# A change to a kernel

A Trainium2 kernel in Tile for eight cores. Each change is traced through the code before it is run; then its result is given, and at the end why.

## The inputs

From the reference program:

~~~python
kernel_name = 'mk_adaln_d1_jaxref_r8_cfa9b4'
~~~

The reference program's inputs, by name, type and shape, before any split over the cores:

~~~text
L0_attn_x: bfloat16 [16, 256, 128]
L0_attn_w_qkv: bfloat16 [128, 3072]
L0_attn_w_o: bfloat16 [1024, 128]
L0_attn_log_p: bfloat16 [16, 1, 1]
L0_attn_log_a: bfloat16 [16, 1, 1]
L0_attn_w1: bfloat16 [32, 32]
L0_attn_b1: bfloat16 [32]
L0_attn_w2: bfloat16 [32, 16]
L0_attn_b2: bfloat16 [16]
L0_ffn_gate_w: bfloat16 [8, 128]
L0_ffn_lb_bias: bfloat16 [8]
L0_ffn_expert_gate_w: bfloat16 [8, 64, 128]
L0_ffn_expert_up_w: bfloat16 [8, 64, 128]
L0_ffn_expert_down_w: bfloat16 [8, 128, 64]
L0_ffn_shared_gate_w: bfloat16 [128, 128]
L0_ffn_shared_up_w: bfloat16 [128, 128]
L0_ffn_shared_down_w: bfloat16 [128, 128]
L0_c: bfloat16 [16, 128]
L0_wmod: bfloat16 [128, 768]
~~~

## The kernel

This version passes the check below. Parts that the changes do not touch are left out, as marked.

~~~python
import ml_dtypes
import numpy as np
import concourse.bass as bass
from concourse import mybir
F32 = mybir.dt.float32
BF = mybir.dt.bfloat16
HF = mybir.dt.float16
A = mybir.ActivationFunctionType
OP = mybir.AluOpType
AX = mybir.AxisListType
PSUM = bass.MemoryType.PSUM
BIG = 1e30
def input_shard_spec():
    m = ("core_a", "core_b", "hbm")
    return {"L0_attn_x": (m, None, None), "L0_c": (m, None)}
def _tables():
    d = np.arange(64)
    inv = 1.0 / 10000.0 ** (np.arange(0, 64, 2, dtype=np.float32) / 64.0)
    ang = np.arange(256, dtype=np.float32)[None, :] * inv[d % 32][:, None].astype(np.float32)
    cos, sin = np.cos(ang), np.sin(ang)
    sin = np.where((d < 32)[:, None], -sin, sin)
    cos, sin = np.tile(cos, (2, 1)), np.tile(sin, (2, 1))
# ... lines 23 to 40 left out
    exn = np.where(np.arange(8)[:, None] == np.arange(512)[None, :] // 64, -BIG, 0.0)
    return cf, cg, cb.astype(np.float16), np.concatenate([exn, ex1], 1).astype(ml_dtypes.bfloat16)
def kernel(tc, ins, outs):
    nc = tc.nc
# ... lines 45 to 51 left out
    with (
        tc.tile_pool(name="one", bufs=1) as one,
        tc.tile_pool(name="two", bufs=2) as two,
        tc.tile_pool(name="dram", bufs=1, space=bass.MemoryType.DRAM) as dram,
        tc.tile_pool(name="pS", bufs=3, space=PSUM) as pS,
        tc.tile_pool(name="pH", bufs=3, space=PSUM) as pH,
        tc.tile_pool(name="pM", bufs=2, space=PSUM) as pM,
        tc.manual_schedule(engines={mybir.EngineType.Activation, mybir.EngineType.SP}),
    ):
        def misc(dt=F32, n=512):
            return pM.tile([128, n], dt, name="misc", tag="misc")
        def hbank():
            return pH.tile([128, 512], F32, name="hb", tag="hb")
        def sbank():
            return pS.tile([128, 512], F32, name="S", tag="S")
        nc.scalar.preload_act_table_set("natural_log_exp_and_others")
        xs = one.tile([128, 2, 2, 128], BF, name="xs")
        wqkv = one.tile([128, 3072], BF, name="wqkv")
        cT = one.tile([128, 2], BF, name="cT")
        wmod = one.tile([128, 768], BF, name="wmod")
        cbt = one.tile([128, cb_np.shape[1]], HF, name="cbt")
        cft = one.tile([128, cf_np.shape[1]], F32, name="cft")
        prm = one.tile([16, 3], BF, name="prm")
        w1a = one.tile([16, 32], BF, name="w1a")
        w1b = one.tile([16, 32], BF, name="w1b")
        w2 = one.tile([32, 16], BF, name="w2")
        b1t = one.tile([128, 32], BF, name="b1t")
        b1c = one.tile([32, 1], BF, name="b1c")
# ... lines 80 to 94 left out
        wo = one.tile([128, 8, 128], BF, name="wo")
        nc.sync.dma_start(out=b1c[:], in_=ins["L0_attn_b1"][:].unsqueeze(1))
        cgt = [one.tile([128, 259], F32, name=f"cg{i}", tag=f"T{15 - i}") for i in range(3)]
# ... lines 98 to 100 left out
        wg = one.tile([128, 5, 128], BF, name="wg")
        wu = one.tile([128, 5, 128], BF, name="wu")
        wd = one.tile([128, 8, 64], BF, name="wd")
        wds = one.tile([128, 128], BF, name="wds")
# ... lines 105 to 110 left out
        exn = one.tile([128, 1024], BF, name="exn")
        nc.gpsimd.memset(exn[:].bitcast(F32), 0.0)
        nc.sync.dma_start(out=exn[0:8, :], in_=exn_d[:, :])
        gw = one.tile([8, 128], BF, name="gw")
        nc.sync.dma_start(out=gw[:], in_=ins["L0_ffn_gate_w"][:, :])
        lb = one.tile([1, 8], BF, name="lb")
        nc.sync.dma_start(out=lb[:], in_=ins["L0_ffn_lb_bias"][:].unsqueeze(0))
        o = 0
        def cut(n):
            nonlocal o
            r = cbt[:, o:o + n]
            o += n
            return r
        ident, cosqh, coskh, sinq, sink = cut(128), cut(256), cut(256), cut(256), cut(256)
        e8, e4, f4, mask8, mask2, mask4 = cut(128), cut(128), cut(128), cut(8), cut(16), cut(4)
        dist8, future, dist4 = cft[:, 0:256], cft[:, 256:512], cft[:, 512:772]
        QZ = one.tile([128, 32, 4, 48], HF, name="QZ")
        QY = one.tile([128, 16, 8, 32], HF, name="QY")
        Kr = one.tile([128, 8, 2, 256], HF, name="Kr")
        Va = one.tile([128, 2, 2, 16, 65], HF, name="Va")
        NP = 3
        Pt = [one.tile([128, 2, 256], HF, name=f"Pt{i}") for i in range(NP)]
        identb = one.tile([128, 128], BF, name="identb")
        nc.vector.tensor_copy(identb[:], ident)
        eps = one.tile([128, 1], F32, name="eps")
        nc.vector.memset(eps[:], -0.5)
        def layernorm(src, dst, n, act=False):
            st = two.tile([128, n, 6], F32, name="st")
            mv = two.tile([128, n, 2], F32, name="mv")
            for i in range(n):
                nc.vector.bn_stats(st[:, i, :], src[:, i, :])
            for i in range(n):
                nc.vector.bn_aggr(mv[:, i, :], st[:, i, :])
            ve = two.tile([128, n], F32, name="ve")
            nc.vector.tensor_scalar(ve[:], mv[:, :, 1], 1e-5, None, OP.add)
            rs = two.tile([128, n], F32, name="rs")
            if act:
                nc.scalar.activation(rs[:], ve[:], A.Ln)
                nc.scalar.activation(rs[:], rs[:], A.Exp, scale=-0.5)
            else:
                nc.gpsimd.tensor_tensor(rs[:], ve[:], eps[:, 0:1].broadcast_to([128, n]), OP.pow)
            for i in range(n):
                nc.vector.tensor_scalar(dst[:, i, :], src[:, i, :], mv[:, i, 0:1], rs[:, i:i + 1], OP.subtract, OP.mult)
        ec = one.tile([128, 2], F32, name="ec")
# ... lines 155 to 157 left out
        sc = one.tile([128, 2], HF, name="sc")
        nc.vector.tensor_tensor(sc[:], ec[:], cT[:], OP.mult)
        xh = one.tile([128, 4, 128], HF, name="xh")
# ... lines 161 to 166 left out
        for q in range(2):
            nc.gpsimd.memset(QY[:, 8 * q:8 * q + 8].bitcast(F32), 0.0)
        pm = misc()
        for i, ch in enumerate((0, 1, 3, 4)):
            nc.tensor.matmul(pm[:, 2 * i:2 * i + 2], wmod[:, ch * 128:ch * 128 + 128], sc[:], start=True, stop=True)
        modT = one.tile([128, 4, 2], F32, name="modT")
# ... lines 173 to 176 left out
        wsw = one.tile([128, 2048], BF, name="wsw")
# ... lines 178 to 182 left out
        hT = one.tile([128, 2, 2, 128], HF, name="hT")
        px = misc(HF, 1024)
        for i in range(4):
            nc.tensor.transpose(px[:, i * 128:i * 128 + 128], xh[:, i, :], ident)
# ... lines 187 to 189 left out
        KF = one.tile([128, 256], F32, name="KF")
        KT4 = one.tile([128, 260], HF, name="KT4")
        W1S = one.tile([128, 2, 32, 4], HF, name="W1S")
        W2S = one.tile([128, 2, 16, 8], HF, name="W2S")
        W1K = one.tile([128, 32, 4], HF, name="W1K")
        KG = one.tile([128, 259], F32, name="KG")
        NX = 3
        XK = [one.tile([128, 4, 2, 256], HF, name=f"XK{i}") for i in range(NX)]
        W1C = one.tile([128, 32, 4], HF, name="W1C")
        W2C = one.tile([128, 16, 4], HF, name="W2C")
        b1p = one.tile([128, 1], F32, name="b1p")
        pp2 = one.tile([128, 3], F32, name="pp2")
        npc2 = one.tile([128, 1], F32, name="npc2")
        l4b = two.tile([128, 259], F32, name="l4b", tag="t1", bufs=4)
        def tables():
            pw = misc()
            nc.tensor.matmul(pw[:, 0:32], e8[0:16, :], w1a[:], start=True, stop=True)
            nc.tensor.matmul(pw[0:64, 32:64], e4[0:16, 0:64], w1b[:], start=True, stop=True, skip_group_check=True)
# ... lines 208 to 215 left out
            nc.vector.tensor_tensor(
                W1K[0:64], pw[0:64, 32:64].unsqueeze(2).broadcast_to([64, 32, 4]),
                mask4[0:64].unsqueeze(1).broadcast_to([64, 32, 4]), OP.mult)
            pe = misc()
            nc.tensor.matmul(pe[:, 0:3], e8[0:16, :], prm[:], start=True, stop=True)
            nc.tensor.matmul(pe[0:64, 3:6], e4[0:16, 0:64], prm[:], start=True, stop=True, skip_group_check=True)
            pp = one.tile([128, 6], F32, name="pp")
# ... lines 223 to 227 left out
            sp = one.tile([128, 6], F32, name="sp")
            sp2 = one.tile([128, 3], F32, name="sp2")
# ... lines 230 to 238 left out
            npc = one.tile([128, 6], F32, name="npc")
# ... lines 240 to 244 left out
            l4 = one.tile([128, 260], F32, name="l4")
# ... lines 246 to 254 left out
        def tables2():
            pw = misc()
            nc.tensor.matmul(pw[0:64, 0:32], e4[0:16, 0:64], w1b[:], start=True, stop=True, tile_position=(0, 0), skip_group_check=True)
            nc.tensor.matmul(pw[64:128, 0:32], e4[0:16, 0:64], w1a[:], start=True, stop=True, tile_position=(0, 64), skip_group_check=True)
            nc.tensor.matmul(pw[:, 64:80], f4[0:32, :], w2[:], start=True, stop=True, skip_group_check=True)
            nc.tensor.matmul(pw[:, 80:81], f4[0:32, :], b1c[:], start=True, stop=True, skip_group_check=True)
            pws = two.tile([128, 96], F32, name="pws", tag="t1", bufs=4)
# ... lines 262 to 273 left out
            k4 = two.tile([128, 259], HF, name="k4", tag="t1", bufs=4)
# ... lines 275 to 280 left out
            yield
        def warm(rhs=wqkv[:, 0:512], bank=hbank):
            nc.tensor.matmul(bank()[:, 0:512], ident, rhs, start=True, stop=True)
        rl = []
        def rope(blk, pair, isk, bank, pool2):
            csh = (coskh if isk else cosqh)[:, blk * 128:blk * 128 + 128]
            sn = (sink if isk else sinq)[:, blk * 128:blk * 128 + 128]
            r = two.tile([128, 2, 2, 2, 128], HF, name="r", bufs=4)
            rl.append(r)
            t1 = two.tile([128, 2, 2, 128], HF, name="t1", tag="t1", bufs=4)
            t2 = two.tile([128, 2, 2, 128], HF, name="t2", bufs=3)
            for s in range(2):
                pq = bank()
                cc = (8 if isk else 0) + 2 * pair + s
                rhs = hT[:, blk].rearrange("p b t -> p (b t)")
# ... lines 296 to 315 left out
        def vproj(blk, eng):
            for b in range(2):
                for s in range(2):
                    pv = misc()
                    nc.tensor.matmul(pv[:], hT[:, blk, b, :], wqkv[:, 2048 + 512 * s:2560 + 512 * s], start=True, stop=True)
                    dst, src = Va[:, blk, b, 8 * s:8 * s + 8, 0:64], pv.rearrange("p (h d) -> p h d", d=64)
                    if eng == "act" or (eng == "mix" and b == 0):
                        nc.scalar.activation(dst, src, A.Copy)
                    else:
                        nc.vector.tensor_copy(dst, src)
                    yield
        Ts, Sb, Xb, Gb, mxs = {}, {}, {}, {}, {}
        def tslot(u):
            i = u % 16
            return one.tile([128, 2, 16 * (i // 2 + 9)], F32, name=f"Tu{i}", tag=f"T{i}")
        def unit_a(g, act):
            n = 8 * (g + 1)
            S = sbank()
# ... lines 334 to 341 left out
            X = two.tile([128, 1024], HF, name="X", bufs=2)
            if act:
                nc.scalar.activation(X[:, 0:2 * n], S[:, 0:2 * n], A.Copy)
            else:
                nc.vector.tensor_copy(X[:, 0:2 * n], S[:, 0:2 * n])
            Sb[g], Xb[g] = S, X
        def unit_b(g):
            n = 8 * (g + 1)
            X = Xb.pop(g)
            G = two.tile([128, 4, 512], HF, name="G", bufs=2)
            for hf in range(2):
                H = hbank()
                m0 = (252 if hf == 0 else 248) - 8 * g
                nc.tensor.matmul(H[:, 0:2 * n], W1K[0:65].rearrange("p c r -> p (c r)"),
                                 KT4[0:65, m0:m0 + n].unsqueeze(1).broadcast_to([65, 2, n]), start=True, stop=False)
                nc.tensor.matmul(H[:, 0:2 * n], W1S[:, hf].rearrange("p c r -> p (c r)"), X[:, 0:2 * n], start=False, stop=True)
                nc.scalar.activation(G[:, hf, 0:2 * n], H[:, 0:2 * n], A.Gelu)
            Gb[g] = G
        def unit_c(g):
            n = 8 * (g + 1)
            S, G = Sb.pop(g), Gb.pop(g)
# ... lines 363 to 365 left out
            T = tslot(g)[:, :, 0:n]
            mx = one.tile([128, 2], F32, name=f"mx{g}")
# ... lines 368 to 374 left out
        def group_a(p, engines):
            n = 16 * (p + 1)
            X = two.tile([128, 1024], HF, name="X", bufs=2)[:, 0:4 * n].rearrange("p (k f) -> p k f", k=2)
            for kb in range(2):
                S = sbank()
                with tc.high_priority(offset=100):
                    for b in range(2):
                        for t in range(4):
                            nc.tensor.matmul(
                                S[32 * t:32 * t + 32, b * n:b * n + n], QY[:, 8 * b + p % 8, 4 * kb + t, :], Kr[:, 4 * kb + t, b, 0:n],
                                start=b == 0, stop=b == 1, tile_position=(0, 32 * t), skip_group_check=True)
                if engines[kb] == "act":
                    nc.scalar.activation(X[:, kb], S[:, 0:2 * n], A.Copy)
                else:
                    with tc.high_priority(offset=200):
                        nc.vector.tensor_copy(X[:, kb], S[:, 0:2 * n])
            D = Dr[p] = dram.tile([16, 16, 2, n], HF, name=f"D{p}")
            nc.sync.dma_start(out=D[:].rearrange("(k h) i b n -> (h i) k (b n)", k=2), in_=X)
        def group_r(p):
            n = 16 * (p + 1)
            D = Dr.pop(p)
            if not XRa:
                XRa.append(one.tile([128, 2, 2, 512], HF, name="XRa", tag="wsw"))
            m0 = 240 - 16 * p
            nc.sync.dma_start(out=XK[p % NX][64:128].rearrange("p q b m -> p (q b) m")[:, :, m0:m0 + n],
                              in_=D[:].rearrange("h (r q) b n -> (h r) (q b) n", q=4))
            XR = XRa[0][:, p % 2, :, 0:2 * n]
            src = D[:].rearrange("h (r z s) b n -> s (h r) z (b n)", z=2, s=2)
            for s_ in range(2):
                nc.sync.dma_start(out=XR[64 * s_:64 * s_ + 64], in_=src[s_])
        def group_u(p):
            n = 16 * (p + 1)
            XR = XRa[0][:, p % 2, :, 0:2 * n]
            for z in range(2):
                u = 2 * p + z
                T = Ts[u] = tslot(u)[:, :, 0:n]
                c0 = 242 - 16 * p - 2 * z
                nc.gpsimd.tensor_tensor(T, XR[:, z].rearrange("p (b n) -> p b n", b=2), KG[:, c0:c0 + n].unsqueeze(1).broadcast_to([128, 2, n]), OP.add)
        def group_b(p, q, heat):
            n = 16 * (p + 1)
            m0 = 240 - 16 * p
            if q == 0:
                Gb[p, 0] = two.tile([128, 4, 512], HF, name="G", bufs=2)
            H = hbank()
            if heat:
                nc.tensor.matmul(H[:, 0:heat], ident, wqkv[:, 0:heat], start=True, stop=True)
            nc.tensor.matmul(H[:, 0:2 * n], W1C.rearrange("p c r -> p (c r)"), XK[p % NX][:, q, :, m0:m0 + n], start=True, stop=True)
            nc.scalar.activation(Gb[p, 0][:, q, 0:2 * n], H[:, 0:2 * n], A.Gelu, bias=b1p[:, 0:1])
        def group_c(p, z):
            n = 16 * (p + 1)
            u = 2 * p + z
            G, T = Gb[p, 0], Ts[u]
            R = sbank()
            for s_ in range(2):
                nc.tensor.matmul(R[64 * s_:64 * s_ + 64, 0:2 * n], W2C.rearrange("p h r -> p (h r)"), G[:, 2 * z + s_, 0:2 * n],
                                 start=True, stop=True, tile_position=(0, 64 * s_), skip_group_check=True)
            mx = mxs[u] = one.tile([128, 2], F32, name=f"mx{u}")
            for b in range(2):
                nc.vector.tensor_tensor_reduce(
                    T[:, b, :], R[:, b * n:b * n + n], T[:, b, :], -1.0, 3e38, OP.add, OP.min, mx[:, b:b + 1])
        PT = [one.tile([128, 2, k + 1, 16, 128], HF, name=f"PT{k}") for k in range(2)]
        late = []
        def unit_exp(u, bs=(0, 1), onact=False):
            k = u // 16
            n = 8 * (u + 1) if k == 0 else 16 * (u // 2 + 1)
            P = Pt[u % NP]
            if k == 0:
                nc.scalar.activation(P[:, :, 0:n], Ts[u], A.Exp, scale=-1.0)
            else:
                for b in bs:
                    nc.scalar.activation(P[:, b, 0:n], Ts[u][:, b, :], A.Exp, scale=-1.0, bias=mxs[u][:, b:b + 1])
            while late:
                late.pop(0)()
            pb = hbank()
            pt = pb.bitcast(HF)[:, 0:512].rearrange("p (b j t) -> p b j t", b=2, j=2)
            if 6 <= u < 16:
                nc.tensor.matmul(pb[:, 256:512], ident, wqkv[:, 0:256], start=True, stop=True)
            for b in bs:
                for jb in range(k + 1):
                    nc.tensor.transpose(pt[:, b, jb, :], P[:, b, jb * 128:jb * 128 + 128], ident)
            if k == 0:
                ii = 8 * u
                nc.vector.tensor_copy(
                    PT[0][:, :, 0, :, ii:ii + 8], pt[:, :, 0, :].rearrange("p b (h i) -> p b h i", i=8))
            else:
                i0, z = 16 * (u // 2 - 8), u % 2
                for b in bs:
                    dst = PT[1][:, b, :, :, i0:i0 + 16].rearrange("p j h (r z s) -> p z j s h r", z=2, s=2)[:, z]
                    src = pt[:, b].rearrange("p j (s h r) -> p j s h r", s=2, r=4)
                    if onact:
                        late.append(lambda dst=dst, src=src: nc.scalar.activation(dst, src, A.Copy))
                    else:
                        nc.vector.tensor_copy(dst, src)
        woG = one.tile([128, 2, 8, 128], HF, name="woG")
        dwG = one.tile([128, 2, 5, 128], HF, name="dwG")
        wgT = one.tile([128, 5, 128], BF, name="wgT")
        wuT = one.tile([128, 5, 128], BF, name="wuT")
        gwT = one.tile([128, 8], BF, name="gwT")
        def prep():
            pg = misc()
            for b in range(2):
                for i, ch in enumerate((2, 5)):
                    nc.tensor.matmul(pg[:, b * 256 + i * 128:b * 256 + i * 128 + 128], sc[:, b:b + 1].broadcast_to([128, 128]),
                                     wmod[:, ch * 128:ch * 128 + 128], start=True, stop=True)
            yield
            mg = two.tile([128, 512], HF, name="mg", tag="t1", bufs=4)
            sg = two.tile([128, 512], HF, name="sgn", tag="t1", bufs=4)
            gab = one.tile([128, 2, 2, 128], HF, name="gab")
            nc.scalar.activation(mg[:], pg[:], A.Abs)
            nc.vector.tensor_scalar(sg[:], pg[:], 0.0, 2.0, OP.is_ge, OP.mult)
            nc.vector.tensor_scalar(mg[:], mg[:], 0.25, None, OP.max)
            nc.vector.scalar_tensor_tensor(gab.rearrange("p b i h -> p (b i h)"), sg[:], -1.0, mg[:], OP.add, OP.mult)
            for b in range(2):
                nc.gpsimd.tensor_tensor(woG[:, b], wo[:], gab[:, b, 0].unsqueeze(1).broadcast_to([128, 8, 128]), OP.mult)
            yield
            for src, dst in ((wg, wgT), (wu, wuT)):
                pw_ = misc(BF, 1024)
                for i in range(5):
                    nc.tensor.transpose(pw_[:, i * 128:i * 128 + 128], src[:, i, :], identb[:])
                yield
                nc.scalar.activation(dst.rearrange("p k h -> p (k h)"), pw_[:, 0:640], A.Copy)
                yield
            pd = misc(BF, 1024)
            for i in range(4):
                nc.tensor.transpose(pd[:, i * 128:i * 128 + 128], wd[:, 2 * i:2 * i + 2, :].rearrange("p e i -> p (e i)"), identb[:])
            nc.tensor.transpose(pd[:, 512:640], wds[:], identb[:])
            nc.tensor.transpose(pd[:, 640:648], gw[:], identb[0:8, 0:8])
            yield
            nc.vector.tensor_copy(gwT[:], pd[:, 640:648])
            for b in range(2):
                nc.vector.scalar_tensor_tensor(
                    dwG[:, b], pd[:, 0:640].rearrange("p (k h) -> p k h", k=5), 0.5,
                    gab[:, b, 1].unsqueeze(1).broadcast_to([128, 5, 128]), OP.mult, OP.mult)
                yield
        x1 = one.tile([128, 2, 2, 128], F32, name="x1")
        hid = one.tile([128, 2, 5, 2, 128], HF, name="hid")
        stat = one.tile([128, 2, 2, 16], HF, name="stat")
        ones = one.tile([128, 128], HF, name="ones")
        onesb = one.tile([1, 128], BF, name="onesb")
        nc.vector.memset(onesb[:], 1.0)
        nsT0 = one.tile([128, 256], BF, name="nsT0")
        nsT1 = one.tile([128, 2, 128], BF, name="nsT1")
        nc.gpsimd.memset(nsT0[:].bitcast(F32), 0.0)
        nc.gpsimd.memset(nsT1[:].bitcast(F32), 0.0)
        x1h = one.tile([128, 2, 2, 128], HF, name="x1h")
        nc.vector.memset(ones[:], 1.0)
        def attn_out(k, bank, ev, bs=(0, 1), lag=0):
            for b in bs:
                On = two.tile([128, 16, 64], HF, name="On")
                for h0, h1 in ((0, 6), (6, 11), (11, 16)):
                    nh = h1 - h0
                    po = bank()
                    pov = po[:, 0:nh * 65].rearrange("p (h d) -> p h d", d=65)
                    for h in range(h0, h1):
                        for jb in range(k + 1):
                            nc.tensor.matmul(pov[:, h - h0, :], PT[k][:, b, jb, h, :], Va[:, jb, b, h, :], start=jb == 0, stop=jb == k)
                    ri = two.tile([128, 6], F32, name="ri")
                    nc.vector.reciprocal(ri[:, 0:nh], pov[:, :, 64])
                    nc.vector.tensor_tensor(On[:, h0:h1, :], pov[:, :, 0:64], ri[:, 0:nh].unsqueeze(2).broadcast_to([128, nh, 64]), OP.mult)
                    yield
                for _ in range(lag):
                    yield
                pot = bank().bitcast(HF)
                for i in range(8):
                    nc.tensor.transpose(pot[:, i * 128:i * 128 + 128], On[:, 2 * i:2 * i + 2, :].rearrange("p h d -> p (h d)"), ident)
                OT = two.tile([128, 8, 128], HF, name="OT")
                if ev == "act":
                    nc.scalar.activation(OT.rearrange("p k t -> p (k t)"), pot[:], A.Copy)
                elif ev == "dve":
                    nc.vector.tensor_copy(OT.rearrange("p k t -> p (k t)"), pot[:])
                else:
                    nc.vector.tensor_copy(OT[:, 0:4].rearrange("p k t -> p (k t)"), pot[:, 0:512])
                    nc.scalar.activation(OT[:, 4:8].rearrange("p k t -> p (k t)"), pot[:, 512:1024], A.Copy)
                yield
                for _ in range(lag):
                    yield
                pa = bank()
                for i in range(8):
                    nc.tensor.matmul(pa[:, 0:128], OT[:, i, :], woG[:, b, i, :], start=i == 0, stop=i == 7)
                nc.vector.tensor_tensor(x1[:, k, b, :], pa[:, 0:128], xs[:, b, k, :], OP.add)
                nc.gpsimd.tensor_copy(x1h[:, k, b, :], x1[:, k, b, :])
                yield
        def attn_out1(b, bank, engines):
            On = two.tile([128, 16, 64], HF, name="On")
            OT = two.tile([128, 8, 128], HF, name="OT")
            pa = []
            def av(h0, h1):
                nh = h1 - h0
                po = bank()
                pov = po[:, 0:nh * 65].rearrange("p (h d) -> p h d", d=65)
                for h in range(h0, h1):
                    for jb in range(2):
                        nc.tensor.matmul(pov[:, h - h0, :], PT[1][:, b, jb, h, :], Va[:, jb, b, h, :], start=jb == 0, stop=jb == 1)
                ri = two.tile([128, 6], F32, name="ri")
                nc.vector.reciprocal(ri[:, 0:nh], pov[:, :, 64])
                nc.vector.tensor_tensor(On[:, h0:h1, :], pov[:, :, 0:64], ri[:, 0:nh].unsqueeze(2).broadcast_to([128, nh, 64]), OP.mult)
            def tr(c0, c1, eng):
                pot = bank().bitcast(HF)
                for i in range(c0, c1):
                    nc.tensor.transpose(pot[:, (i - c0) * 128:(i - c0) * 128 + 128], On[:, 2 * i:2 * i + 2, :].rearrange("p h d -> p (h d)"), ident)
                dst = OT[:, c0:c1].rearrange("p k t -> p (k t)")
                if eng == "act":
                    nc.scalar.activation(dst, pot[:, 0:(c1 - c0) * 128], A.Copy)
                else:
                    nc.vector.tensor_copy(dst, pot[:, 0:(c1 - c0) * 128])
            def proj(c0, c1):
                if not pa:
                    pa.append(bank())
                for i in range(c0, c1):
                    nc.tensor.matmul(pa[0][:, 0:128], OT[:, i, :], woG[:, b, i, :], start=i == 0, stop=i == 7)
            av(0, 6)
            yield
            av(6, 12)
            yield
            tr(0, 3, engines[0])
            av(12, 16)
            yield
            tr(3, 6, engines[1])
            proj(0, 3)
            yield
            tr(6, 8, engines[2])
            proj(3, 6)
            yield
            proj(6, 8)
            nc.vector.tensor_tensor(x1[:, 1, b, :], pa[0][:, 0:128], xs[:, b, 1, :], OP.add)
            nc.gpsimd.tensor_copy(x1h[:, 1, b, :], x1[:, 1, b, :])
            yield
        def ffn(k, bank):
            xh2 = two.tile([128, 2, 128], HF, name="xh2")
            layernorm(x1[:, k], xh2, 2)
            for _ in range(6):
                yield
            h2 = two.tile([128, 2, 128], HF, name="h2")
            pl = bank()
            for b in range(2):
                nc.tensor.matmul(pl[:, 8 * b:8 * b + 8], onesb[:], lb[:], start=b == 0, stop=False, skip_group_check=True)
            ph = bank().bitcast(HF)
            for b in range(2):
                nc.tensor.transpose(ph[:, b * 128:b * 128 + 128], xh2[:, b, :], ident)
                nc.vector.tensor_scalar(h2[:, b, :], ph[:, b * 128:b * 128 + 128], modT[:, 3, b:b + 1], modT[:, 2, b:b + 1], OP.mult, OP.add)
                nc.tensor.matmul(pl[:, 8 * b:8 * b + 8], h2[:, b, :], gwT[:], start=False, stop=b == 1, skip_group_check=True)
            yield
            yield
            sg = two.tile([128, 2, 8], F32, name="sg")
            nc.scalar.activation(sg[:], pl[:, 0:16].rearrange("p (b e) -> p b e", b=2), A.Tanh, scale=0.5)
            nc.vector.tensor_scalar(sg[:], sg[:], 1.0, 0.5, OP.add, OP.mult)
            m8 = two.tile([128, 2, 8], F32, name="m8")
            rp = two.tile([128, 2, 8], F32, name="rp")
            for b in range(2):
                nc.vector.max(m8[:, b, :], sg[:, b, :])
            dn = two.tile([128, 2], F32, name="dn")
            nc.vector.scalar_tensor_tensor(dn[:], m8[:, :, 0], 1e-8, m8[:, :, 1], OP.add, OP.add)
            nc.vector.memset(m8[:, :, 2:8], -1.0)
            for b in range(2):
                nc.vector.match_replace(rp[:, b, :], m8[:, b, :], sg[:, b, :], -1.0)
            nsel = two.tile([128, 2, 8], BF, name="nsel")
            nc.vector.tensor_scalar(nsel[:], rp[:], 0.0, None, OP.is_ge)
            for _ in range(5):
                yield
            pn = bank().bitcast(BF)
            for b in range(2):
                nc.tensor.transpose(pn[0:8, b * 128:b * 128 + 128], nsel[:, b, :], identb[:])
            nc.vector.tensor_copy(nsT0[0:8, :], pn[0:8, 0:256])
            nc.vector.tensor_scalar(stat[:, k, :, 8:16], rp[:], 0.0, None, OP.is_lt)
            nc.vector.reciprocal(dn[:], dn[:])
            for b in range(2):
                nc.vector.scalar_tensor_tensor(stat[:, k, b, 0:8], sg[:, b, :], dn[:, b:b + 1], stat[:, k, b, 8:16], OP.mult, OP.mult)
            yield
            yield
            h2f = h2.rearrange("p b t -> p (b t)")
            def gate_up(ck):
                pg = bank()
                gt = pg[:, 0:256]
                masked = ck < 4
                nc.tensor.matmul(gt, wgT[:, ck, :], h2f, start=True, stop=not masked, skip_group_check=True)
                if masked:
                    nc.tensor.matmul(gt, exn[:, ck * 128:ck * 128 + 128], nsT0[:], start=False, stop=True, skip_group_check=True)
                nc.tensor.matmul(pg[:, 256:512], wuT[:, ck, :], h2f, start=not masked, stop=True, skip_group_check=True)
                return pg
            prev = None
            for ck in range(6):
                cur = gate_up(ck) if ck < 5 else None
                if prev is not None:
                    th = two.tile([128, 256], F32, name="th")
                    u = two.tile([128, 256], HF, name="u")
                    v = two.tile([128, 256], HF, name="v")
                    nc.scalar.activation(th[:], prev[:, 0:256], A.Tanh, scale=0.5)
                    nc.scalar.activation(u[:], prev[:, 256:512], A.Copy)
                    nc.vector.scalar_tensor_tensor(v[:], th[:], 1.0, prev[:, 0:256], OP.add, OP.mult)
                    nc.gpsimd.tensor_tensor(hid[:, k, ck - 1].rearrange("p b t -> p (b t)"), v[:], u[:], OP.mult)
                prev = cur
                yield
        def ffn_late(b, bank, mid=None):
            k = 1
            xh2 = two.tile([128, 1, 128], HF, name="xl")
            layernorm(x1[:, k, b:b + 1], xh2, 1)
            yield
            h2 = two.tile([128, 128], HF, name="hl")
            pl = bank()
            nc.tensor.matmul(pl[:, 0:8], onesb[:], lb[:], start=True, stop=False, skip_group_check=True)
            ph = bank().bitcast(HF)
            nc.tensor.transpose(ph[:, 0:128], xh2[:, 0, :], ident)
            nc.vector.tensor_scalar(h2[:], ph[:, 0:128], modT[:, 3, b:b + 1], modT[:, 2, b:b + 1], OP.mult, OP.add)
            nc.tensor.matmul(pl[:, 0:8], h2[:], gwT[:], start=False, stop=True, skip_group_check=True)
            yield
            sg = two.tile([128, 8], F32, name="sl")
            nc.scalar.activation(sg[:], pl[:, 0:8], A.Tanh, scale=0.5)
            groups = ((0, 1), (2, 3), (4,))
            pgs = []
            def gate_up(cks):
                pg = bank()
                m = len(cks)
                for j, ck in enumerate(cks):
                    nc.tensor.matmul(pg[:, j * 128:j * 128 + 128], wgT[:, ck, :], h2[:], start=j == 0, stop=False, skip_group_check=True)
                for j, ck in enumerate(cks):
                    nc.tensor.matmul(pg[:, (m + j) * 128:(m + j) * 128 + 128], wuT[:, ck, :], h2[:], start=False, stop=j == m - 1, skip_group_check=True)
                return pg
            nc.vector.tensor_scalar(sg[:], sg[:], 1.0, 0.5, OP.add, OP.mult)
            m8 = two.tile([128, 8], F32, name="ml")
            rp = two.tile([128, 8], F32, name="rl")
            nc.vector.max(m8[:], sg[:])
            dn = two.tile([128, 1], F32, name="dl")
            nc.vector.scalar_tensor_tensor(dn[:], m8[:, 0:1], 1e-8, m8[:, 1:2], OP.add, OP.add)
            nc.vector.memset(m8[:, 2:8], -1.0)
            nc.vector.match_replace(rp[:], m8[:], sg[:], -1.0)
            sel = two.tile([128, 8], BF, name="el")
            nc.vector.tensor_scalar(sel[:], rp[:], 0.0, None, OP.is_lt)
            nc.vector.tensor_scalar(stat[:, k, b, 8:16], rp[:], 0.0, None, OP.is_lt)
            nc.vector.reciprocal(dn[:], dn[:])
            nc.vector.scalar_tensor_tensor(stat[:, k, b, 0:8], sg[:], dn[:], sel[:], OP.mult, OP.mult)
            pgs = [gate_up(groups[0])]
            pn = bank().bitcast(BF)
            nc.tensor.transpose(pn[0:8, 0:128], sel[:], identb[:])
            nsT = nsT1[:, b]
            nc.vector.tensor_copy(nsT[0:8, :], pn[0:8, 0:128])
            yield
            if mid:
                mid()
            hm = one.tile([128, 4, 128], HF, name=f"hm{b}")
            for gi, cks in enumerate(groups):
                pg = pgs[gi]
                m = len(cks)
                w = m * 128
                if gi < 2:
                    pgs.append(gate_up(groups[gi + 1]))
                th = two.tile([128, 256], F32, name="th")
                u = two.tile([128, 256], HF, name="u")
                v = two.tile([128, 256], HF, name="v")
                nc.scalar.activation(th[:, 0:w], pg[:, 0:w], A.Tanh, scale=0.5)
                nc.scalar.activation(u[:, 0:w], pg[:, w:2 * w], A.Copy)
                nc.vector.scalar_tensor_tensor(v[:, 0:w], th[:, 0:w], 1.0, pg[:, 0:w], OP.add, OP.mult)
                dst = hm[:, 2 * gi:2 * gi + 2, :].rearrange("p k t -> p (k t)") if gi < 2 else hid[:, k, 4, b, :]
                nc.vector.tensor_tensor(dst, v[:, 0:w], u[:, 0:w], OP.mult)
                yield
            mk = two.tile([128, 4, 128], HF, name="mk")
            pk = bank()
            for j in range(4):
                nc.tensor.matmul(pk[:, j * 128:j * 128 + 128], exn[:, 512 + j * 128:640 + j * 128], nsT, start=j == 0, stop=j == 3, skip_group_check=True)
            nc.scalar.activation(mk.rearrange("p k t -> p (k t)"), pk[:], A.Copy)
            nc.vector.tensor_tensor(hid[:, k, 0:4, b, :], hm[:], mk[:], OP.mult)
            yield
        def run(g):
            for _ in g:
                pass
        def chain(*gens):
            for g in gens:
                yield from g
        def step(g, n=1):
            for _ in range(n):
                next(g, None)
        def group_loop(p0, p1, side, engines, heat):
            for p in range(p0, p1):
                group_u(p)
                group_b(p, 0, heat)
                step(side)
                group_b(p, 1, heat)
                if p + 3 < p1:
                    group_a(p + 3, engines)
                if p + 2 < p1:
                    group_r(p + 2)
                step(side)
                group_b(p, 2, heat)
                if p > p0:
                    group_c(p - 1, 0)
                    group_c(p - 1, 1)
                step(side)
                group_b(p, 3, heat)
                step(side)
            group_c(p1 - 1, 0)
            group_c(p1 - 1, 1)
        def mlp_phase(gs, side, per, act):
            gs = list(gs)
            unit_a(gs[0], act)
            for i, g in enumerate(gs):
                if i + 1 < len(gs):
                    unit_a(gs[i + 1], act)
                unit_b(g)
                if i:
                    unit_c(gs[i - 1])
                step(side, per(g))
            unit_c(gs[-1])
            run(side)
        cyc = [0]
        def anybank():
            cyc[0] += 1
            return (sbank, hbank, misc)[cyc[0] % 3]()
        tb = tables()
        step(tb)
        for i in range(4):
            run(rope(0, i, True, anybank, i > 0))
            warm()
            run(rope(0, i, False, anybank, False))
            warm()
            if i == 2:
                step(tb)
        run(tb)
        for _ in range(5):
            warm(rl[-2][:, 0].rearrange("p q b t -> p (q b t)"))
        side = chain(*[rope(1, i, isk, misc, isk) for i in range(4) for isk in (True, False)], vproj(0, "act"), vproj(1, "mix"))
        rs_ = side
        side = chain((next(rs_) for _ in range(9)), tables2(), rs_)
        step(side, 2)
        mlp_phase(range(0, 16), side, lambda g: 3 if g < 4 else 2, False)
        side = prep()
        for g in range(0, 16):
            if g in (4, 7, 11):
                group_a({4: 8, 7: 9, 11: 10}[g], ("act", "dve"))
            if g in (8, 12):
                group_r(8 + (g == 12))
            unit_exp(g)
            step(side, 1)
        run(side)
        side = chain(attn_out(0, misc, "dve", (0, 1), 1), ffn(0, misc))
        with tc.manual_schedule(engines={mybir.EngineType.PE}):
            group_loop(8, 16, side, ("act", "dve"), 0)
        for g in range(16, 32):
            unit_exp(g, (0,))
        ff = side
        side = attn_out1(0, anybank, ("dve", "dve", "dve"))
        for g in range(16, 32):
            unit_exp(g, (1,), g in (19, 22, 25, 28, 30))
            if g % 3 == 0:
                step(side)
        run(side)
        mine = one.tile([128, 8], F32, name="mine")
        every = one.tile([128, 8, 8], F32, name="every")
        def exchange():
            pst = anybank()
            for i in range(4):
                nc.tensor.matmul(pst[:, 0:16], ones[:], stat[:, i // 2, i % 2, :], start=i == 0, stop=i == 3)
            psv = pst[:, 0:16].rearrange("p (f e) -> p f e", e=2)
            for e in range(2):
                nc.vector.tensor_copy(mine[64 * e:64 * e + 64, :], psv[64 * e:64 * e + 64, :, e])
            with tc.collective(replica_groups=[list(range(8))], shared_outs=[every[:]], sems=1) as cc:
                (sem,) = cc.sems
                inc = cc.remote_dma_broadcast_einops(every[:], mine[:], remote_sem=sem, repeat="R p f -> S p R f")
                cc.wait_inc(sem, inc, acquire=[every[:]])
        at, f0, f1 = attn_out1(1, anybank, ("act", "act", "act")), ffn_late(0, anybank), ffn_late(1, anybank, exchange)
        for it in (f0, ff, at, at, ff, f0, at, ff, at, f0, at, at, ff, f1, ff, f0, f1, f0, f1, f0):
            if it is at or it is f1:
                with tc.high_priority(offset=300):
                    step(it)
            else:
                step(it)
        run(ff)
        run(f0)
        run(f1)
        tot = one.tile([128, 2, 4], F32, name="tot")
        nc.vector.tensor_reduce(tot.rearrange("p s c -> p (s c)"), every[:].rearrange("p r f -> p f r"), axis=AX.X, op=OP.add)
        cnt = one.tile([128, 4], F32, name="cnt")
        nc.vector.tensor_scalar(cnt[:], tot[:, 1, :], 1.0, None, OP.max)
        nc.vector.reciprocal(cnt[:], cnt[:])
        wm = one.tile([128, 4], F32, name="wm")
        nc.vector.tensor_tensor(wm[:], cnt[:], tot[:, 0, :], OP.mult)
        dwS = one.tile([128, 2, 4, 128], HF, name="dwS")
        for ck in range(4):
            if ck % 2:
                nc.scalar.activation(dwS[:, :, ck, :], dwG[:, :, ck, :], A.Copy, scale=wm[:, ck:ck + 1])
            else:
                nc.vector.tensor_scalar(dwS[:, :, ck, :], dwG[:, :, ck, :], wm[:, ck:ck + 1], None, OP.mult)
        fin = one.tile([128, 2, 256], BF, name="fin")
        fulls = one.tile([128, 2, 8, 256], BF, name="fulls", tag="QY")
        full = [fulls[:, b] for b in range(2)]
        for b in range(2):
            pf = anybank()
            for par in range(2):
                for k in range(2):
                    dst = pf[64 * k:64 * k + 64, par * 128:par * 128 + 128]
                    nc.tensor.matmul(dst, ident[:, par::2], x1h[:, k, b, :], start=par == 0, stop=False, tile_position=(0, 64 * k), skip_group_check=True)
            for ck in (4, 0, 1, 2, 3):
                for par in range(2):
                    for k in range(2):
                        dst = pf[64 * k:64 * k + 64, par * 128:par * 128 + 128]
                        rhs = dwS[:, b, ck, :] if ck < 4 else dwG[:, b, 4, :]
                        nc.tensor.matmul(dst, hid[:, k, ck, b, par::2], rhs, start=False, stop=ck == 3 and par == 1, tile_position=(0, 64 * k), skip_group_check=True)
            if b:
                nc.scalar.activation(fin[:, b, :], pf[:, 0:256], A.Copy)
            else:
                nc.vector.tensor_copy(fin[:, b, :], pf[:, 0:256])
        with tc.collective(replica_groups=[list(range(8))], shared_outs=[fulls[:]], sems=2) as cc:
            incs = [cc.remote_dma_broadcast_einops(full[b], fin[:, b, :], remote_sem=cc.sems[b], repeat="R p f -> S p R f") for b in range(2)]
            for b in range(2):
                cc.wait_inc(cc.sems[b], incs[b], acquire=[full[b]])
        ov = out[:, :, :].rearrange("(r b) (p t) h -> b p r (t h)", b=2, t=2)
        for b in range(2):
            nc.sync.dma_start(out=ov[b], in_=full[b])
~~~

## The check

Each version is built for the chip and then run in the instruction-level simulator with its race detector on. The run must end, and the outputs must be finite and agree with the reference within bounds. A version can fail by a data race, a semaphore race, a deadlock, NaN or inf, wrong values, a read of memory that it has not written, or a refusal by the build. The simulator fills memory that was never written with NaN and refuses most reads of bytes that still belong to an earlier tile. Tile gives a tile its slot at its first write; tiles of one tag take their slots in the order in which the code first writes them, while other ready work may be reordered; a deadlock over slots is found when the kernel is built.

## Change 1, to the kernel above

~~~diff
--- before.py
+++ after.py
@@ -554,13 +554,13 @@
                 nc.vector.tensor_tensor(x1[:, k, b, :], pa[:, 0:128], xs[:, b, k, :], OP.add)
                 nc.gpsimd.tensor_copy(x1h[:, k, b, :], x1[:, k, b, :])
                 yield
-        def attn_out1(b, bank, engines):
+        def attn_out1(b, engines):
             On = two.tile([128, 16, 64], HF, name="On")
             OT = two.tile([128, 8, 128], HF, name="OT")
             pa = []
             def av(h0, h1):
                 nh = h1 - h0
-                po = bank()
+                po = hbank()
                 pov = po[:, 0:nh * 65].rearrange("p (h d) -> p h d", d=65)
                 for h in range(h0, h1):
                     for jb in range(2):
@@ -569,7 +569,7 @@
                 nc.vector.reciprocal(ri[:, 0:nh], pov[:, :, 64])
                 nc.vector.tensor_tensor(On[:, h0:h1, :], pov[:, :, 0:64], ri[:, 0:nh].unsqueeze(2).broadcast_to([128, nh, 64]), OP.mult)
             def tr(c0, c1, eng):
-                pot = bank().bitcast(HF)
+                pot = sbank().bitcast(HF)
                 for i in range(c0, c1):
                     nc.tensor.transpose(pot[:, (i - c0) * 128:(i - c0) * 128 + 128], On[:, 2 * i:2 * i + 2, :].rearrange("p h d -> p (h d)"), ident)
                 dst = OT[:, c0:c1].rearrange("p k t -> p (k t)")
@@ -579,7 +579,7 @@
                     nc.vector.tensor_copy(dst, pot[:, 0:(c1 - c0) * 128])
             def proj(c0, c1):
                 if not pa:
-                    pa.append(bank())
+                    pa.append(hbank())
                 for i in range(c0, c1):
                     nc.tensor.matmul(pa[0][:, 0:128], OT[:, i, :], woG[:, b, i, :], start=i == 0, stop=i == 7)
             av(0, 6)
@@ -664,13 +664,13 @@
                     nc.gpsimd.tensor_tensor(hid[:, k, ck - 1].rearrange("p b t -> p (b t)"), v[:], u[:], OP.mult)
                 prev = cur
                 yield
-        def ffn_late(b, bank, mid=None):
+        def ffn_late(b, bank, lbank, mid=None):
             k = 1
             xh2 = two.tile([128, 1, 128], HF, name="xl")
             layernorm(x1[:, k, b:b + 1], xh2, 1)
             yield
             h2 = two.tile([128, 128], HF, name="hl")
-            pl = bank()
+            pl = lbank()
             nc.tensor.matmul(pl[:, 0:8], onesb[:], lb[:], start=True, stop=False, skip_group_check=True)
             ph = bank().bitcast(HF)
             nc.tensor.transpose(ph[:, 0:128], xh2[:, 0, :], ident)
@@ -739,6 +739,9 @@
         def chain(*gens):
             for g in gens:
                 yield from g
+        def sidebank():
+            cyc[0] += 1
+            return (sbank, hbank)[cyc[0] % 2]()
         def step(g, n=1):
             for _ in range(n):
                 next(g, None)
@@ -810,7 +813,7 @@
         for g in range(16, 32):
             unit_exp(g, (0,))
         ff = side
-        side = attn_out1(0, anybank, ("dve", "dve", "dve"))
+        side = attn_out1(0, ("dve", "dve", "dve"))
         for g in range(16, 32):
             unit_exp(g, (1,), g in (19, 22, 25, 28, 30))
             if g % 3 == 0:
@@ -829,8 +832,8 @@
                 (sem,) = cc.sems
                 inc = cc.remote_dma_broadcast_einops(every[:], mine[:], remote_sem=sem, repeat="R p f -> S p R f")
                 cc.wait_inc(sem, inc, acquire=[every[:]])
-        at, f0, f1 = attn_out1(1, anybank, ("act", "act", "act")), ffn_late(0, anybank), ffn_late(1, anybank, exchange)
-        for it in (f0, ff, at, at, ff, f0, at, ff, at, f0, at, at, ff, f1, ff, f0, f1, f0, f1, f0):
+        at, f0, f1 = attn_out1(1, ("act", "act", "act")), ffn_late(0, misc, sbank), ffn_late(1, sidebank, sidebank, exchange)
+        for it in (f0, at, at, at, f0, at, at, f0, at, ff, f0, ff, f1, f0, ff, f1, f0, f1):
             if it is at or it is f1:
                 with tc.high_priority(offset=300):
                     step(it)
~~~

### Trace

1. The hunks, in order.
 - `attn_out1(b, engines)` loses its `bank` parameter. `po` and `pa` become `hbank()` (pool pH, tag hb, 3 slots), and `pot` becomes `sbank().bitcast(HF)` (pool pS, tag S, 3 slots).
 - `ffn_late` gains `lbank`, used only for `pl`.
 - `sidebank()` is new: it bumps `cyc` and returns S or hb in turn.
 - The `attn_out1(0, ...)` call drops `anybank`.
 - `ffn_late(0, misc, sbank)` moves f0 to tag misc (pM, 2 slots) with `pl` in S. f1 uses `sidebank` for both. The list of steps goes from 20 to 18 entries in a new order.

2. Names and signatures. Both calls of `attn_out1` now pass `(b, engines)`. `ffn_late(1, sidebank, sidebank, exchange)` binds `mid=exchange`; f0 keeps `mid=None`. `sidebank` reads `cyc`, assigned later in the same function as `cyc = [0]`, but it is first called from f1's second step, after that assignment. `misc()` without arguments gives `[128, 512]` F32, the shape of `hbank()` and `sbank()`, so every `.bitcast(HF)` still gives 1024 columns and every slice fits a 2 KiB bank.

3. Step counts in the new list. The positions are 1 f0, 2-4 at, 5 f0, 6-7 at, 8 f0, 9 at, 10 ff, 11 f0, 12 ff, 13 f1, 14 f0, 15 ff, 16 f1, 17 f0, 18 f1. `attn_out1` has six yields, and `at` appears at 2, 3, 4, 6, 7, 9: six. Its last part, which writes `x1[:, 1, 1, :]`, is position 9, before f1's layernorm at 13. f0's layernorm at 1 reads `x1[:, 1, 0]`, written by `run(side)` before the list. f1 has three steps in the list, so `exchange` runs in `run(f1)`, after `ff` and f0 are exhausted.

4. Where `ff` stands at position 1. `group_loop(8, 16, ...)` steps it 8 x 4 = 32 times. `attn_out` with lag 1 yields 3+1+1+1+1 = 7 per batch, 14 in all. `ffn` yields 6 (to 20), 2 (to 22), 5 (to 27), 2 (to 29), then one per `ck`. Step 30 is ck 0, 31 is ck 1, 32 is ck 2. So the ck=2 tile, `prev = cur`, sits in misc with its readers in step 33, which is position 10. One of the two misc slots (A) is held through all of f0's first three steps.

5. Question: does f0 in misc deadlock against that held tile?
 - Position 5: `ph` takes slot B and is released after the `h2` tensor_scalar.
 - Position 8: `pgs = [gate_up(groups[0])]` takes B. Then `pn` needs a slot while A holds ff's ck 2 and B holds pgs[0].
 - pgs[0] is read at position 11; ck 2 is read at position 10. Both are later in the code than `pn`, so everything depends on whether those readers can go ahead.

6. Readers of ck 2: `nc.scalar.activation(th[:], prev[:, 0:256], A.Tanh, ...)`, the `u` copy, and the DVE `v`. ACT is in program order under `manual_schedule`. The ACT work between positions 8 and 10 is f0's `sg` Tanh, which reads `pl` (tag S), not `pn`; position 9 has none. `pn`'s own reader is a DVE copy into `nsT`, and DVE is not manual. PE is manual only inside the `with` around `group_loop`, so a transpose waiting for a slot does not hold other ready PE work. Thus th, u and v of ck 2 run, A is released, and `pn` takes A.

7. The misc order from there.
 - Position 10's `gate_up(3)` follows `pn` in order and takes A after the `nsT` copy. The ck 2 readers do not depend on it.
 - Position 11's `gate_up(groups[1])` finds A = ck 3, B = pgs[0]; pgs[0] is read in that same step by ACT and DVE work that needs no new bank. B passes to pgs[1].
 - Position 12's `gate_up(4)` waits for ck 3, read at 12 by ACT work behind position 11's. A passes to ck 4.
 - Position 14's `gate_up(groups[2])` waits for pgs[1], read at 14. B passes to pgs[2].
 - Position 15 reads ck 4 and opens nothing. Position 17 reads pgs[2]. `run(f0)` opens `pk` with both slots free.
 Each wait ends on readers that need no later misc tile, so no cycle appears.

8. Tags th, u, v (two slots each) are shared by ff and f0. First writes go ff(10), f0(11), ff(12), f0(14), ff(15), f0(17). th at 12 needs th at 10 released by its `v`, which needs only ck 2 and an older v slot. u and v are freed by the `hid` or `hm` multiply. ACT can stall here but has an answer each time.

9. Tag S in the list: tr(0,3) at 4, `pl` at 5, tr(3,6) at 6, tr(6,8) at 7. The fourth tile needs one of three slots. `pl` is held until ACT's Tanh at position 8, behind the ACT copy of tr(6,8) at 7. Would that lock? No: the first tr's slot is freed by ACT's copy at position 4. Head ranges agree too: tr(3,6) reads heads 6 to 11, written by `av(6, 12)`, and tr(6,8) heads 12 to 15, written by `av(12, 16)`.

10. Tag hb during `attn_out1(0)`, next to `pb = hbank()` of `unit_exp`. Side steps come after g = 18, 21, 24, 27, 30, the sixth in `run(side)`. `pa` opens after g = 27 and is held to the end, leaving two slots. pb28 is read by a deferred ACT copy popped in `unit_exp(29)` before pb29 is made; pb30 likewise in 31. Those copies read only their own `pt`. `proj(3, 6)` and `proj(6, 8)` wait on `OT`, fed through tag S by DVE, so `pa` needs no later hb tile. In the list, `po` three times and then `pa` make four; each `po` is freed by DVE reciprocal and multiply.

11. f1 in `sidebank`: pl and ph fall in different pools, then pgs[0] and pn, then the later gate_ups alternate, with one `anybank()` for `pst`. At most four are live over six slots, and `at`'s `pa` was read at position 9. Each but `pl` is freed by readers not waiting on a later one; `pl`'s reader waits on `ph`, which takes the other pool.

12. PSUM flags. The Trainium skill's PSUM page says a `first_mm` clears bits over a whole bank on the quadrants written, so shared banks would matter. Here `pl`, each `pg`, `pn`, `pk` and `pa` are each a separate tile in its own bank, and each opens with one `start` before its accumulations. `pa` interleaves with transposes only in other banks.

13. Data moved in time. `stat[:, 1, 0]` is written by f0 at 8 and `stat[:, 1, 1]` by f1 at 18, both before `exchange` reads them. `hid[:, 0, 2..4]` is written at 10, 12, 15. The semaphore count, the replica groups and the remote writes are untouched. Left-out lines (parts of `unit_a`, `unit_c`, `rope`) precede these phases and are not relied on.

14. Weighing. The riskiest new access is f0's `pn` transpose, waiting with both misc slots occupied. It closes at `nc.scalar.activation(th[:], prev[:, 0:256], A.Tanh, scale=0.5)` of position 10 and its sibling readers, which depend on nothing behind `pn`. Remaining doubt lies in how the scheduler treats that wait. The forecast is a pass.

Verdict before the run: it passes the check (chance of passing: 83 in 100).

### Result

The version passed the check.

## Why change 1 passed

A near version deadlocked:

~~~text
concourse.bass_interp.DeadlockException: Deadlock detected!
Tile misc_2218 (needed by I-2219, InstMatmult from kernel.py::676) is waiting for a slot of tag 'misc' (without tag= or offset=, a tile's tag is its name) of pool 'pM' (bufs=2); all of that tag's slots are held by misc_1897, misc_2216.
If the tiles on a line above must be live at the same time, raise bufs= for their tag or give some of them another tag.
Core 0, ins I-2220, InstTensorScalarPtr from kernel.py::677 deadlocked waiting for instruction I-2219, InstMatmult from kernel.py::676 to complete in instruction I-2220
[cut]
~~~

From that version to this one:

~~~diff
--- before.py
+++ after.py
@@ -665,5 +665,5 @@
                 prev = cur
                 yield
-        def ffn_late(b, bank, mid=None):
+        def ffn_late(b, bank, lbank, mid=None):
             k = 1
             xh2 = two.tile([128, 1, 128], HF, name="xl")
@@ -671,5 +671,5 @@
             yield
             h2 = two.tile([128, 128], HF, name="hl")
-            pl = bank()
+            pl = lbank()
             nc.tensor.matmul(pl[:, 0:8], onesb[:], lb[:], start=True, stop=False, skip_group_check=True)
             ph = bank().bitcast(HF)
@@ -833,6 +833,6 @@
                 inc = cc.remote_dma_broadcast_einops(every[:], mine[:], remote_sem=sem, repeat="R p f -> S p R f")
                 cc.wait_inc(sem, inc, acquire=[every[:]])
-        at, f0, f1 = attn_out1(1, ("act", "act", "act")), ffn_late(0, misc), ffn_late(1, sidebank, exchange)
-        for it in (at, at, f0, at, f0, at, f0, at, at, f1, ff, f0, ff, f1, ff, f0, f1, f0, f1, f0):
+        at, f0, f1 = attn_out1(1, ("act", "act", "act")), ffn_late(0, misc, sbank), ffn_late(1, sidebank, sidebank, exchange)
+        for it in (f0, at, at, at, f0, at, at, f0, at, ff, f0, ff, f1, f0, ff, f1, f0, f1):
             if it is at or it is f1:
                 with tc.high_priority(offset=300):
~~~

The tight point is tag `misc`, with two slots. After `group_loop` makes 32 side steps, `ff` is suspended holding the ck 2 bank in `prev`; its readers are traced at the first `ff` in the list. In f0's second step `pl` must stay live while `ph` is transposed, because `h2` comes from `ph` and feeds the closing matmul of `pl`.

The near version took both from `misc`. Its message shows the third tile, misc_2218, wanted by a matmul whose result I-2220, an `InstTensorScalarPtr`, awaits: `ph` and the `h2` line. The holders misc_1897 and misc_2216 are likely the ck 2 bank and `pl`. The ck 2 bank is freed by ACT's `th` and `u` and by `v`; ACT keeps code order under `manual_schedule`, and f0's `sg` Tanh comes before the first `ff` in that list. That Tanh waits for `pl`, `pl` for `h2`, `h2` for `ph`, and `ph` for a slot.

Here `pl = lbank()` with `sbank` puts `pl` in tag S, so `ph` gets the second `misc` slot and the Tanh can run. Later `pn` also finds both slots taken, but the ck 2 readers are not behind it on ACT. The rule, slots held until their readers finish, comes from the code's tags and the message. Reordering the list alone, with `pl` still in `misc`, is not run.

On a chip. No chip run of this version is shown, and a pass in the simulator leaves that open.

The trace in hindsight. The forecast was right, and steps 4 to 7 decided it: ck 2 holds one slot, `pl` sits in tag S, and the ACT order leaves the ck 2 readers free while `pn` waits. The near run supports the part about `pl`: with `pl` in `misc`, and with another step list in which f0's Tanh also precedes the first `ff`, the build deadlocked at `ph`. It does not test the `pn` wait.

Step 12 is false: "each opens with one `start`". In `ffn`, `gate_up(4)` has `masked` False, so both its matmuls start: the gate with `start=True` and the up with `start=not masked`. The gate group has already stopped and its data stays, so the values hold.

The closing doubt about the `pn` wait is settled for this build. Step 13 relied on no left-out line.

To carry over. When helpers are moved onto a small tile tag, list the tiles a suspended generator still holds. For each new tile that must wait, check that at least one slot is freed by readers that neither depend on that tile, directly or through other work, nor sit behind a dependent of that tile on an engine kept in code order.
